# A change to a kernel

A Trainium2 kernel in raw Bass. Each change is traced through the code before it is run; then its result is given, and at the end why.

## The inputs

From the reference program:

~~~python
kernel_name = 'mk_seq_preln_d2_jaxref_r8_110f9f'
~~~

The reference program's inputs, by name, type and shape:

~~~text
L0_attn_hidden_states: float32 [2, 512, 512]
L0_attn_wq: float32 [4096, 512]
L0_attn_wk: float32 [1024, 512]
L0_attn_wv: float32 [1024, 512]
L0_attn_wo: float32 [512, 4096]
L0_ffn_gate_t: int32 [1792, 512]
L0_ffn_up_t: int32 [1792, 512]
L0_ffn_down_t: int32 [512, 1792]
L0_ffn_gate_s: float32 [1792]
L0_ffn_up_s: float32 [1792]
L0_ffn_down_s: float32 [512]
L1_attn_w_qkv: float32 [1536, 512]
L1_attn_b_qkv: float32 [1536]
L1_attn_w_out: float32 [512, 512]
L1_attn_b_out: float32 [512]
L1_ffn_A: float32 [64, 16, 512]
L1_ffn_B: float32 [64, 512, 16]
L1_ffn_Wr: float32 [64, 512]
~~~

## The kernel

This version passes the check below. Parts that the changes do not touch are left out, as marked.

~~~python
from contextlib import ExitStack
import numpy as np
import concourse.bass as bass
from concourse import mybir
P = 128
F32 = mybir.dt.float32
F32R = mybir.dt.float32r
I32 = mybir.dt.int32
ALU = mybir.AluOpType
ACT = mybir.ActivationFunctionType
BATCH, SEQ, D = 2, 512, 512
TOK = BATCH * SEQ
NT = TOK // P
DC = D // P
QT = SEQ // P
HEADS0, KV0, HD0 = 32, 8, 128
PER_KV = HEADS0 // KV0
# ... lines 18 to 29 left out
        self.dram, self.x, self.ident = dram, x, ident
        self.xT_hi, self.xT_lo = xT_hi, xT_lo
        self.ident_in, self.ln_loaded, self.ln_semaphores = ident_in, ln_loaded, ln_semaphores
        self.stats, self.moments = stats, moments
def wait(engine, semaphore, value):
    if isinstance(value, int) and value <= 0:
        return
    engine.wait_ge(semaphore, value)
def product(nc, out, left, right, start, stop):
    nc.tensor.matmul(out, left[0], right[0], start=start, stop=False)
    nc.tensor.matmul(out, left[0], right[1], start=False, stop=False)
    return nc.tensor.matmul(out, left[1], right[0], start=False, stop=stop)
LN_SEMAPHORES = ("stats_done", "moments_done", "var_done", "root_done", "inverse_done", "normal_done",
                 "turned_done", "hi_done", "lo_done")
def take_moments(nc, dve, m, number, t):
    stats_done, moments_done = m.ln_semaphores[:2]
    nc.vector.bn_stats(m.stats[:, t, :], m.x[:, t, :]).then_inc(stats_done, 1)
    dve.wait_ge(stats_done, number * NT + t + 1)
    nc.vector.bn_aggr(m.moments[:, t, :], m.stats[:, t, :]).then_inc(moments_done, 1)
class LayerNorm:
    def __init__(self, nc, m, ctx, number, parts_before, parts, normal, turned, load=None):
# ... lines 51 to 53 left out
        self.shifted, self.deviation, self.inverse = (
            ctx.enter_context(nc.sbuf_tensor(f"ln{number}_{what}", [P, NT], F32)) for what in ("shifted", "deviation", "inverse"))
# ... lines 56 to 70 left out
        at = self.columns(part)
        nc.vector.tensor_scalar(self.shifted[:, at], self.moments[:, at, 1], EPS, None, ALU.add).then_inc(var_done, 1)
    def invert(self, dve, part):
        nc, m, count = self.nc, self.m, self.parts_before + part + 1
        _, _, _, root_done, inverse_done, _, _, _, _ = m.ln_semaphores
        at = self.columns(part)
# ... lines 77 to 107 left out
        at = self.columns(part)
# ... lines 109 to 140 left out
SIDE = {0: "keys", 1: "values", 2: "out", 3: "out", 4: "keys", 5: "values", 6: "out", 7: "out"}
PIECES = [("wk", 0, 1), ("wq", 0, 2), ("wv", 0, 2), ("wq", 1, 3), ("wo", 0, 4), ("wo", 1, 4), ("wo", 2, 5),
# ... lines 143 to 148 left out
OUTPUTS = [x for s in range(GROUP) for x in
           ([(s, "out", 0), (s, "out", 1)] if SIDE[s] == "out" else []) + [(s, "attend", 0)]]
def attention0_phase(nc, m, ctx, block, base, ffn):
    dram = m.dram
    def at(what, shape, offset, dt=F32):
# ... lines 154 to 156 left out
    def sem(what):
        return ctx.enter_context(nc.semaphore(f"a0_{what}"))
    by_cos, by_sin, rotated = (at(what, [P, SEQ], 2048 * w) for w, what in enumerate(("by_cos", "by_sin", "rotated")))
    cos_q, sin_q, cos_k, sin_k = (at(what, [P, SEQ], 6144 + 2048 * w) for w, what in enumerate(("cos_q", "sin_q", "cos_k", "sin_k")))
    values_turned = at("values_turned", [P, SEQ], 14336)
    attended = pair("attended", [P, BATCH, PER_KV, SEQ], 2 * CHUNK, 16384)
    wo = pair("wo", [P, PER_KV, D], 6 * CHUNK, 8192)
    keys = pair("keys", [P, BATCH, SEQ], 8 * CHUNK, 4096)
    values = pair("values", [P, BATCH, QT, HD0], 9 * CHUNK, 4096)
    probsT = pair("probsT", [P, 2, SEQ], 10 * CHUNK, 4096)
    probs = at("probs", [P, 2, SCORE_AT[QT]], 11 * CHUNK)
    wk = pair("wk", [P, DC, HD0], 11 * CHUNK + 10240, 2048)
    wv = pair("wv", [P, DC, HD0], 11 * CHUNK + 14336, 2048)
    small = 11 * CHUNK + 18432
    query = pair("query", [P, 4, SEQ], GATE_AT, 8192)
# ... lines 172 to 174 left out
    wq = pair("wq", [P, PER_KV, DC, HD0], RAW_AT, 8192)
# ... lines 176 to 180 left out
    piece_hi, piece_split = sem("piece_hi"), sem("piece_split")
# ... lines 182 to 189 left out
    attend_made, attended_hi, attended_split = sem("attend_made"), sem("attended_hi"), sem("attended_split")
# ... lines 191 to 203 left out
    def piece_count(g, what, which):
        names = [x[:2] for x in PIECES]
        return len(FIRST_PIECES) + len(PIECES) * g + names.index((what, which)) + 1
# ... lines 207 to 211 left out
        if what in ("keys", "values"):
# ... lines 213 to 223 left out
        at = PROJECTIONS.index((s, what)) - 2
        gb = g if at >= 0 else g - 1
        sb_, before = PROJECTIONS[at]
# ... lines 227 to 233 left out
        at = OUTPUTS.index((s, what, half)) - 2
# ... lines 235 to 251 left out
    def _(sp):
# ... lines 253 to 257 left out
        for c, (what, which) in enumerate(FIRST_PIECES):
# ... lines 259 to 268 left out
        def group(g, last):
            for c, (what, which, _) in enumerate(PIECES):
# ... lines 271 to 273 left out
                done = len([x for x in PIECES[:c] if x[0] == "wo"]) if last else c
# ... lines 275 to 284 left out
    def _(pool):
# ... lines 286 to 325 left out
        for c, (what, which) in enumerate(FIRST_PIECES[:SLOTS]):
# ... lines 327 to 335 left out
        def group(g, last):
            for s in range(GROUP):
# ... lines 338 to 341 left out
                for c, (what, which, step) in enumerate(PIECES):
# ... lines 343 to 347 left out
                    if last:
                        done = len([x for x in PIECES[:c] if x[0] == "wo"])
                        before = (2 if slot == 0 else 1) + len(
                            [x for x in range(c) if (len(FIRST_PIECES) + x) % SLOTS == slot and PIECES[x][0] == "wo"])
                    else:
                        done = c
# ... lines 354 to 364 left out
    def _(pe):
# ... lines 366 to 369 left out
        def make_query(g, s, chunks):
            u = (s + 3) % GROUP
            b, j = u // PER_KV, u % PER_KV
            bank = projection_bank(g, s, "query")
# ... lines 374 to 390 left out
        def make_keys(g, s):
            b = 1 if s < 4 else 0
            bank = projection_bank(g, s, "keys")
# ... lines 394 to 399 left out
        def make_values(g, s):
            b = 1 if s < 4 else 0
            bank = projection_bank(g, s, "values")
            wait_projection_bank(pe, g, s, "values")
            wait(pe, piece_split, weights_ready("wv", 0, g if b else g + 1))
# ... lines 405 to 411 left out
                last = nc.tensor.transpose(ps_proj[:, projection_bank(g, s, "values"), t * P:(t + 1) * P],
                                           values_turned[:, t * P:(t + 1) * P], m.ident[:])
            last.then_inc(values_placed, 1)
        def score(g, s, place):
# ... lines 416 to 420 left out
            if place == 0:
                wait(pe, rotation_split, query_rotation(gu, u))
                if u == 0:
                    wait(pe, rotation_split, rotation(gu - 1, 4, "keys"))
                elif u == PER_KV:
                    wait(pe, rotation_split, rotation(gu, 0, "keys"))
# ... lines 427 to 429 left out
            product(nc, ps_score[:, place % 2, 0:P * (i + 1)], q, k, True, True).then_inc(score_made, 1)
# ... lines 431 to 439 left out
        def attend(g, u, t):
            n = GROUP * g + u
            b = u // PER_KV
            bank = OUTPUTS.index((u, "attend", 0)) % 2
# ... lines 444 to 451 left out
        def make_out(g, s, half):
            b = 1 if s < 4 else 0
            t = 2 * (s % 2) + half
            bank = OUTPUTS.index((s, "out", half)) % 2
            gw = g - 1 if b else g
            wait_output_bank(pe, g, s, "out", half)
            if half == 0 and s in (2, 6):
                wait(pe, attended_split, GROUP * gw + PER_KV * (b + 1))
            for j in range(PER_KV):
                if half == 0 and s in (2, 6):
                    wait(pe, piece_split, weights_ready("wo", j, gw))
                at = slice(t * P, (t + 1) * P)
                last = product(nc, ps_out[:, bank, :], (attended[0][:, b, j, at], attended[1][:, b, j, at]),
                               (wo[0][:, j, :], wo[1][:, j, :]), j == 0, j == PER_KV - 1)
            last.then_inc(out_made, 1)
        def step(g, s):
            n = GROUP * g + s
            if present(g, s, "score"):
                score(g, s, 0)
                score(g, s, 1)
            if present(g, s, "attend"):
                turn(n, s, 0)
                turn(n, s, 1)
            if present(g, s, SIDE[s]):
                if SIDE[s] == "out":
                    make_out(g, s, 0)
                    make_out(g, s, 1)
                elif SIDE[s] == "keys":
                    make_keys(g, s)
                else:
                    make_values(g, s)
            if present(g, s, "score"):
                score(g, s, 2)
                score(g, s, 3)
            if present(g, s, "query"):
                make_query(g, s, [0, 1])
            if SIDE[s] == "values" and present(g, s, "values"):
                place_values(g, s)
            if present(g, s, "attend"):
                attend(g, s, 0)
                turn(n, s, 2)
                attend(g, s, 1)
                turn(n, s, 3)
            if present(g, s, "query"):
                make_query(g, s, [2, 3])
            if present(g, s, "attend"):
                attend(g, s, 2)
                attend(g, s, 3)
# ... lines 500 to 525 left out
    def _(dve):
# ... lines 527 to 538 left out
        def mask(g, s, place):
# ... lines 540 to 555 left out
            nc.vector.tensor_tensor_reduce(
                out=probs[:, slot, at:at + w], in0=src, in1=causal[:, SEQ - w:SEQ], scale=-float(HD0) ** -0.5,
                scalar=-LOWEST, op0=ALU.add, op1=ALU.min, accum_out=least[:, slot, i:i + 1]).then_inc(score_masked, 1)
# ... lines 559 to 564 left out
        def rotate(g, s, what):
            bank = projection_bank(g, s, what)
# ... lines 567 to 576 left out
        def add_out(g, s, h):
            t = (1 if s < 4 else 0) * QT + 2 * (s % 2) + h
            count = out_count(g, s, h)
            dve.wait_ge(out_made, count)
            wait(dve, out_added, count - QT)
            nc.vector.tensor_tensor(m.x[:, t, :], ps_out[:, OUTPUTS.index((s, "out", h)) % 2, :],
                                    m.x[:, t, :], ALU.add).then_inc(out_added, 1)
        def split_values(g, s):
            b = 1 if s < 4 else 0
            dve.wait_ge(values_hi, values_count(g, s))
            nc.vector.tensor_tensor(values[1][:, b], ps_proj[:, projection_bank(g, s, "values"), :].rearrange(
                "p (t d) -> p t d", t=QT), values[0][:, b].bitcast(F32), ALU.subtract).then_inc(values_split, 1)
# ... lines 589 to 591 left out
        def step(g, s):
            n = GROUP * g + s
            if present(g, s, "score"):
                mask(g, s, 0)
                mask(g, s, 1)
            if present(g, s, "attend"):
                split_turned(g, s, 0)
                split_turned(g, s, 1)
            side = SIDE[s] if present(g, s, SIDE[s]) else None
            if side == "out":
                add_out(g, s, 0)
                add_out(g, s, 1)
            if present(g, s, "score"):
                mask(g, s, 2)
                mask(g, s, 3)
            if side == "keys":
                rotate(g, s, "keys")
            if present(g, s, "attend"):
                split_turned(g, s, 2)
            if present(g, s, "score"):
                invert(g, s)
            if present(g, s, "attend"):
                split_turned(g, s, 3)
            if side == "values":
                split_values(g, s)
            if present(g, s, "query"):
                rotate(g, s, "query")
            if present(g, s, "attend"):
                b, j = s // PER_KV, s % PER_KV
                dve.wait_ge(attended_hi, n + 1)
                nc.vector.tensor_tensor(attended[1][:, b, j, :], ps_out[:, OUTPUTS.index((s, "attend", 0)) % 2, :],
                                        attended[0][:, b, j, :].bitcast(F32), ALU.subtract).then_inc(attended_split, 1)
# ... lines 624 to 673 left out
    def _(act):
# ... lines 675 to 701 left out
        def turn_values(g, s):
            act.wait_ge(values_made, values_count(g, s))
            nc.scalar.copy(values_turned[:], ps_proj[:, projection_bank(g, s, "values"), :]).then_inc(values_copied, 1)
# ... lines 705 to 710 left out
        def step(g, s):
            n = GROUP * g + s
            if present(g, s, "attend"):
                round_turned(g, s, 0)
                round_turned(g, s, 1)
            if present(g, s, "score"):
                exponent(g, s, 0)
                exponent(g, s, 1)
            side = SIDE[s] if present(g, s, SIDE[s]) else None
            if side == "values":
                turn_values(g, s)
            if present(*step_before(g, s), "query"):
                round_rotated(*step_before(g, s), "query")
            if present(g, s, "score"):
                exponent(g, s, 2)
                exponent(g, s, 3)
            if present(g, s, "attend"):
                round_turned(g, s, 2)
                round_turned(g, s, 3)
            if side == "values":
                round_values(g, s)
            if present(g, s, "score"):
                slot = (s + 1) % 2
                act.wait_ge(total_inverted, n + 2)
                for i in range(QT):
                    tile = probs[:, slot, SCORE_AT[i]:SCORE_AT[i + 1]]
                    nc.scalar.activation(tile, tile, ACT.Copy, scale=inverse[:, slot, i:i + 1]).then_inc(probs_ready, 1)
            if side == "keys":
                round_rotated(g, s, "keys")
            if present(g, s, "attend"):
                b, j = s // PER_KV, s % PER_KV
                act.wait_ge(attend_made, 4 * n + 4)
                wait(act, out_made, NT * g if b else NT * g - PER_KV)
                nc.scalar.copy(attended[0][:, b, j, :],
                               ps_out[:, OUTPUTS.index((s, "attend", 0)) % 2, :]).then_inc(attended_hi, 1)
# ... lines 746 to 768 left out
class Ffn0:
    def __init__(self, nc, m, ctx, base):
        self.nc, self.m = nc, m
        def at(what, shape, offset, dt=F32):
            return nc.alloc_sbuf_tensor_at(f"f0_{what}", shape, dt, offset=base + offset)
        def sem(what):
            return ctx.enter_context(nc.semaphore(f"f0_{what}"))
# ... lines 776 to 786 left out
        self.ps_gate = ctx.enter_context(nc.psum_tensor("ps_gate", [P, 2, 512], F32))
        self.ps_up = ctx.enter_context(nc.psum_tensor("ps_up", [P, 2, 512], F32))
        self.ps_out = ctx.enter_context(nc.psum_tensor("ps_out", [P, QT, 512], F32))
# ... lines 790 to 793 left out
        self.made, self.silu_done, self.hidden_made = sem("made"), sem("silu_done"), sem("hidden_made")
# ... lines 795 to 817 left out
    def split_hi(self, act, f, k, use):
        for w, hi in enumerate((self.gate[0][:, k], self.up[0][:, k], self.down[0][:, f, :])):
            act.wait_ge(self.raw_in[k][w], 16 * use)
            if w == 0:
                wait(act, self.made, 2 * f - 2)
# ... lines 823 to 828 left out
    def scalar(self, act):
        nc = self.nc
        def chunk(f, k, use, last=False):
            if not last:
                self.split_hi(act, f + 1, 1 - k, use + k)
            for b in range(BATCH):
                q = 2 * f + b
                act.wait_ge(self.columns_copied, f + 1)
                act.wait_ge(self.made, q + 1)
# ... lines 838 to 874 left out
        def chunk(f, k, last=False):
# ... lines 876 to 896 left out
    def add_out(self, dve, t):
# ... lines 898 to 901 left out
        nc.vector.tensor_tensor(m.x[:, t, :], m.x[:, t, :], self.hidden[:, t % 2, :], ALU.add).then_inc(self.out_added, 1)
        dve.wait_ge(self.out_added, t + 1)
        take_moments(nc, dve, m, 2, t)
    def tensor(self, pe, bank_read, reads):
        nc, m, gate, up, down, hidden0 = self.nc, self.m, self.gate, self.up, self.down, self.hidden0
        def make(f, k, b):
# ... lines 908 to 918 left out
            last.then_inc(self.made, 1)
# ... lines 920 to 943 left out
    def second_sequence(self, pe, t, chunks):
        nc, down, hidden1 = self.nc, self.down, self.hidden1
        at = slice((t - QT) * P, (t - QT + 1) * P)
        for f in chunks:
            mm = product(nc, self.out_bank(t), (hidden1[0][:, f, at], hidden1[1][:, f, at]),
# ... lines 949 to 951 left out
            elif t == NT - 1:
                mm.then_inc(self.chunk_free, 1)
CHUNK = 4 * D * 4
GATE_AT = FC * CHUNK
RAW_AT = GATE_AT + 16384
# ... lines 957 to 962 left out
HPC = P // HD1
CHUNKS1 = HEADS1 // HPC
STEPS1 = 2 * HPC
UNITS1 = CHUNKS1 * STEPS1
PAIRS = HPC // 2
# ... lines 968 to 974 stand in the diff
        return nc.alloc_sbuf_tensor_at(f"a1_{what}", shape, dt, offset=base + offset)
    def pair(what, shape, offset, size):
        return at(f"{what}_hi", shape, offset, F32R), at(f"{what}_lo", shape, offset + size, F32R)
    def sem(what):
        return ctx.enter_context(nc.semaphore(f"a1_{what}"))
    stacked_q = at("stacked_q", [P, BATCH, PAIRS, 2, SEQ], 0, F32R)
    stacked_k = at("stacked_k", [P, BATCH, PAIRS, SEQ], 4 * CHUNK, F32R)
    values = at("values", [P, BATCH, QT, HPC, 2, HD1], 6 * CHUNK, F32R)
    values_turned = at("values_turned", [P, SEQ], 7 * CHUNK)
    out_bias = at("out_bias", [P, D], 7 * CHUNK + 2048)
    attended = pair("attended", [P, SEQ], 7 * CHUNK + 4096, 2048)
    probs = at("probs", [P, 4, SCORE_AT[QT]], 8 * CHUNK)
    probsT = pair("probsT", [P, 2, SCORE_AT[QT]], 8 * CHUNK + 20480, 10240)
    wq, wk, wv = (pair(what, [P, DC, P], GATE_AT + 4096 * w, 2048) for w, what in enumerate(("wq", "wk", "wv")))
    wo = pair("wo", [P, D], GATE_AT + 12288, 2048)
# ... lines 990 to 993 left out
    query, keys = pair("query", [P, SEQ], HIDDEN0_AT, 2048), pair("keys", [P, SEQ], HIDDEN0_AT + 4096, 2048)
# ... lines 995 to 997 left out
    bias = at("bias", [P, 3, CHUNKS1], SMALL_AT + 192)
# ... lines 999 to 1002 left out
    ps_score, ps_turn, ps_side = ffn.ps_gate, ffn.ps_out, ffn.ps_out[:, 3, :]
    ps_attend = ffn.ps_up[:, 0, :]
    ps_back = ffn.ps_up[:, 1, :].rearrange("p (t n) -> p t n", t=QT)
    raw_in = [sem(f"{w}_in") for w in ("wq", "wk", "wv", "wo")]
    query_out, keys_out, stacked_q_in, stacked_k_in = sem("query_out"), sem("keys_out"), sem("stacked_q_in"), sem("stacked_k_in")
    bias_in, causal_in, out_bias_in = sem("bias_in"), sem("causal_in"), sem("out_bias_in")
    pick_in, zeros_set, stack_zero = [sem(f"pick_in{b}") for b in range(BATCH)], sem("zeros_set"), sem("stack_zero")
    wait_passed, wait_passed_sp = sem("wait_passed"), sem("wait_passed_sp")
# ... lines 1011 to 1016 stand in the diff
    total_inverted, attend_summed, result_made = sem("total_inverted"), sem("attend_summed"), sem("result_made")
# ... lines 1018 to 1039 stand in the diff
    def period(c, s):
        return 2 * c + {"keys": 1, "values": 1, "spread": 1, "query": 2, "out": -1}[SIDE1[s % 8]] + s // 8
# ... lines 1042 to 1048 stand in the diff
        at = ("wq", "wk", "wv").index(what)
        return at + 1 if isinstance(c, int) and c == 0 else 3 + 4 * (c - 1) + at + 1
    def unit(c, s, ahead):
        c, u = (c, s + ahead) if s + ahead < STEPS1 else (c + 1, s + ahead - STEPS1)
        return (c, u) if not isinstance(c, int) or 0 <= c < CHUNKS1 else None
    def result_period(c, s):
        return 2 * c - 1 + s // 8 if s % 8 == 1 and (not isinstance(c, int) or (1 <= c if s < 8 else 0 <= c < CHUNKS1)) else None
    def each_chunk(engine, step):
        step(-1, STEPS1 - 2)
        step(-1, STEPS1 - 1)
        for s in range(STEPS1):
            step(0, s)
        with engine.Fori(1, CHUNKS1 - 1) as c:
            for s in range(STEPS1):
                step(c, s)
        for s in range(STEPS1):
            step(CHUNKS1 - 1, s)
        for s in range(8):
            step(CHUNKS1, s)
    DMAS_Q, DMAS_K = 6, 4
    spill_q = nc.dram_tensor("a1_spill_q", (BATCH, 2, P, SEQ), F32).ap()
    spill_k = nc.dram_tensor("a1_spill_k", (BATCH, 2, P, SEQ), F32).ap()
# ... lines 1071 to 1073 left out
    def read_back(pool, c, s):
        what, b = SIDE1[s % 8], batch_of(s)
        p = period(c, s)
        wait(pool, score_made, 4 * HPC * (p - 1))
        wait(pool, query_out if what == "query" else keys_out, 2 * 16 * (p + 1))
        pool.sem_inc(wait_passed_pool, 1)
        if what == "query":
            for place, part in enumerate((0, 0, 1)):
                for e in range(2):
                    rows = spill_q[b, part].rearrange("(a e d) n -> e d a n", a=PAIRS, e=2)
                    at = 32 * place + HD1 * e
                    pool.dma_start(stacked_q[at:at + HD1, b, :, e, :], rows[e]).then_inc(stacked_q_in, 16)
        else:
            for place, part in enumerate((0, 1, 0)):
                rows = spill_k[b, part].rearrange("(a r) n -> r a n", a=PAIRS)
                pool.dma_start(stacked_k[32 * place:32 * place + 32, b], rows).then_inc(stacked_k_in, 16)
            pool.dma_start(stacked_k[96:P, b].rearrange("p a n -> p (a n)"),
                             dram["slope"][c if s < 8 else c + 1]).then_inc(stacked_k_in, 16)
    @block.sync
    def _(sp):
# ... lines 1094 to 1100 left out
        def write_out(c, s):
            what, b = SIDE1[s % 8], batch_of(s)
            wait(sp, operand_split, operand_count(c, s))
            sp.sem_inc(wait_passed_sp, 1)
            if what == "query":
                wait(sp, stacked_q_in, 16 * DMAS_Q * (period(c, s) - 1))
            else:
                wait(sp, stacked_k_in, 16 * DMAS_K * (period(c, s) - 1))
            for part in range(2):
                src, dst, done = (query, spill_q, query_out) if what == "query" else (keys, spill_k, keys_out)
                sp.dma_start(dst[b, part], src[part][:].bitcast(F32)).then_inc(done, 16)
        def load(c, what, of):
            w = ("wq", "wk", "wv", "wo").index(what)
            wait(sp, piece_split, piece_count(of - 1, what))
            sp.sem_inc(wait_passed_sp, 1)
            sp.dma_start(raw[:, w, :], dram[what + "1"][of]).then_inc(raw_in[w], 16)
        def chunk(c):
            write_out(c, 0)
            if not isinstance(c, int) or c < CHUNKS1 - 1:
                for what in ("wq", "wk", "wv"):
                    load(c, what, c + 1)
# ... lines 1122 to 1134 stand in the diff
        chunk(CHUNKS1 - 1)
    @block.gpsimd
    def _(pool):
        pool.wait_ge(ffn.weights_split, 3 * FC)
        nc.gpsimd.memset(zeros[:], 0.0).then_inc(zeros_set, 1)
        pool.wait_ge(zeros_set, 1)
        def split(landed, count, what):
            w = ("wq", "wk", "wv", "wo").index(what)
            pair_ = (wq, wk, wv, wo)[w]
            src, zero = raw[:, w, :], zeros[:]
            if what != "wo":
                src, zero = (x.rearrange("p (c n) -> p c n", c=DC) for x in (src, zero))
            pool.wait_ge(raw_in[w], 16 * landed)
            nc.gpsimd.tensor_tensor(pair_[0][:], src, zero, ALU.add).then_inc(piece_hi, 1)
            pool.wait_ge(piece_hi, count)
            nc.gpsimd.tensor_tensor(pair_[1][:], src, pair_[0][:].bitcast(F32), ALU.subtract).then_inc(piece_split, 1)
        def add_out_bias():
            pool.wait_ge(out_bias_in, 16)
            pool.wait_ge(m.ln_semaphores[LN_SEMAPHORES.index("normal_done")], 3 * NT)
            for t in range(NT):
                nc.gpsimd.tensor_tensor(m.x[:, t, :], m.x[:, t, :], out_bias[:], ALU.add).then_inc(bias_added, 1)
        def chunk(c):
            more = not isinstance(c, int) or c < CHUNKS1 - 1
            first = isinstance(c, int) and c == 0
            if first:
# ... lines 1160 to 1177 stand in the diff
            pool.dma_start(stacked_q[96:P, b].rearrange("p a e n -> p (a e n)"),
                           dram["pick"][:, b * 2 * PAIRS * SEQ:(b + 1) * 2 * PAIRS * SEQ]).then_inc(pick_in[b], 16)
            nc.gpsimd.memset(stacked_q[0:96, b].rearrange("p a e n -> p (a e n)").bitcast(F32), 0.0).then_inc(stack_zero, 1)
            pool.wait_ge(stack_zero, b + 1)
        pool.wait_ge(ffn.made, 2 * FC)
# ... lines 1183 to 1221 stand in the diff
                wait(pe, stacked_q_in, 16 * DMAS_Q * (2 * cu + b + 1))
                wait(pe, stacked_k_in, 16 * DMAS_K * (2 * cu + b + 1))
            wait(pe, score_masked, 4 * n + i - 1)
            nc.tensor.matmul(ps_score[:, i % 2, 0:P * (i + 1)], stacked_q[:, b, j // 2, j % 2, i * P:(i + 1) * P],
                             stacked_k[:, b, j // 2, 0:P * (i + 1)], start=True, stop=True).then_inc(score_made, 1)
        def turn(cu, u, t):
            n = STEPS1 * cu + u
# ... lines 1229 to 1231 left out
            for k in ((t,) if t < 2 else (2, 3)):
                for i in range(k, QT):
                    at = SCORE_AT[i] + k * P
                    to = KEY_AT[k] - TURNED_AT[t] + (i - k) * P
                    last = nc.tensor.transpose(ps_turn[:, t, to:to + P], probs[:, u % 4, at:at + P], m.ident[:])
            last.then_inc(turned, 1)
        def attend(cu, u, part):
# ... lines 1239 to 1245 stand in the diff
                last = nc.tensor.matmul(
                    ps_attend[0:2 * HD1, k * P:SEQ], values[:, b, k, j].rearrange("p h d -> p (h d)"),
                    probsT[part][:, u % 2, KEY_AT[k]:KEY_AT[k] + SEQ - k * P],
# ... lines 1249 to 1257 stand in the diff
                wait(pe, result_made, four)
            for t in range(QT):
                last = nc.tensor.transpose(ps_back[:, t], gathered[:, t * P:(t + 1) * P], m.ident[:])
            last.then_inc(gathered_turned, 1)
        def turn_result(p):
            wait(pe, result_made, 2 * p + 2)
            for t in range(QT):
                last = nc.tensor.transpose(ps_back[:, t], result[:, t].rearrange("p j d -> p (j d)"), m.ident[:])
            last.then_inc(result_turned, 1)
        half = FC // 2
        ffn.tensor(pe, bank_read, reads)
        ffn.second_sequence(pe, 4, range(FC))
        ffn.second_sequence(pe, 5, range(half))
# ... lines 1271 to 1283 stand in the diff
                turn(*turning, 0)
                turn(*turning, 1)
            if scoring:
                score(*scoring, 0)
                score(*scoring, 1)
            if turning:
                turn(*turning, 2)
            if attending:
                attend(*attending, 0)
            if scoring:
                score(*scoring, 2)
                score(*scoring, 3)
# ... lines 1296 to 1312 stand in the diff
    @block.vector
    def _(dve):
        ffn.vector(dve)
        for t in range(QT):
# ... lines 1317 to 1327 left out
        def add_bias(c, s):
            what = side(c, s)
            of = c + 1 if what == "query" or s >= 8 else c
            add = bias[:, 0 if what == "query" else 1, bass.ds(of, 1)]
            dve.wait_ge(side_made, side_count(c, s))
            wait(dve, operand_split, operand_count(c, s) - 2)
            if what == "query":
                nc.vector.tensor_scalar(biased_q[:], ps_side, add, None, ALU.add).then_inc(side_read, 1)
            else:
                nc.vector.tensor_scalar(biased_k[:], ps_side, add, None, ALU.add).then_inc(side_read, 1)
# ... lines 1338 to 1352 left out
        def split_turned(cu, u, t):
            at = slice(TURNED_AT[t], TURNED_AT[t] + TURNED_WIDTH[t])
            dve.wait_ge(turned_hi, 3 * (STEPS1 * cu + u) + t + 1)
            nc.vector.tensor_tensor(probsT[1][:, u % 2, at], ps_turn[:, t, 0:TURNED_WIDTH[t]],
                                    probsT[0][:, u % 2, at].bitcast(F32), ALU.subtract).then_inc(turned_split, 1)
        def divide(cu, u):
            half, count = u // 4 % 2, 4 * cu + u // 4 + 1
            wait(dve, gathered_turned, count)
            nc.vector.reciprocal(inverse[:], total[:, half]).then_inc(total_inverted, 1)
            nc.vector.tensor_reduce(summed[:].rearrange("p i j d -> p (i j) d"),
                                    ps_back.rearrange("p i (j h d) -> p (i j) d h", j=4, h=2),
                                    mybir.AxisListType.X, ALU.add).then_inc(attend_summed, 1)
            dve.wait_ge(total_inverted, count)
            dve.wait_ge(attend_summed, count)
            nc.vector.tensor_tensor(result[:, :, 4 * half:4 * half + 4, :], summed[:],
                                    inverse[:].unsqueeze(3).to_broadcast((P, QT, 4, HD1)), ALU.mult).then_inc(result_made, 1)
        def step(c, s):
            scoring, turning = unit(c, s, 3), unit(c, s, 1)
            c1, s1, side1 = earlier(c, s, 1)
            c2, s2, side2 = earlier(c, s, 2)
            last_steps = isinstance(c, int) and c == CHUNKS1
            if s == 5 and unit(c, s, 0):
                wait(dve, attended_split, 2 * c)
                nc.vector.tensor_copy(value_bias[:], bias[:, 2, bass.ds(c, 1)]).then_inc(value_bias_set, 1)
            if s % 4 == 1 and unit(c2, s2, 0):
# ... lines 1378 to 1401 stand in the diff
                mask(*scoring, 1)
            if turning:
                split_turned(*turning, 0)
                split_turned(*turning, 1)
            if side1 == "spread":
                b = batch_of(s1)
                dve.wait_ge(values_hi, period(c1, s1) + 1)
                heads = values[:, b].rearrange("p t j h d -> p (t j) h d")
                nc.vector.tensor_tensor(heads[:, :, 1, :], ps_side.rearrange("p (n d) -> p n d", d=HD1),
                                        heads[:, :, 0, :].bitcast(F32), ALU.subtract).then_inc(side_read, 1)
            if result_period(c1, s1) is not None:
                p = result_period(c1, s1)
                dve.wait_ge(value_bias_set, c1 + 1 if s1 >= 8 else c1)
                dve.wait_ge(attended_hi, p + 1)
                nc.vector.scalar_tensor_tensor(attended[1][:], ps_back.rearrange("p t n -> p (t n)"), value_bias[:],
                                               attended[0][:].bitcast(F32), ALU.add, ALU.subtract).then_inc(attended_split, 1)
            if scoring:
                mask(*scoring, 2)
# ... lines 1420 to 1426 stand in the diff
        norm.shift(dve, 1)
        dve.wait_ge(causal_in, 16)
        step(-1, 13)
# ... lines 1430 to 1436 stand in the diff
        each_chunk(dve, step)
    @block.scalar
    def _(act):
        ffn.scalar(act)
        norm.root(act, 0)
        norm.round(act, 0)
        def exponent(cu, u, i):
            n = STEPS1 * cu + u
            tile = probs[:, u % 4, SCORE_AT[i]:SCORE_AT[i + 1]]
            if i == 0 and u % 4 == 0:
                wait(act, total_inverted, 4 * cu + u // 4 - 1)
# ... lines 1448 to 1450 left out
        def round_turned(cu, u, t):
            n = STEPS1 * cu + u
            at = slice(TURNED_AT[t], TURNED_AT[t] + TURNED_WIDTH[t])
# ... lines 1454 to 1457 left out
        def gather(cu, u):
# ... lines 1459 to 1461 left out
            act.wait_ge(attend_made, STEPS1 * cu + u + 1)
            nc.scalar.copy(gathered[rows], ps_attend[0:2 * HD1]).then_inc(attend_read, 1)
        def round_operand(c, s):
            what = side(c, s)
            src, hi = (biased_q, query[0]) if what == "query" else (biased_k, keys[0])
            wait(act, query_out if what == "query" else keys_out, 2 * 16 * period(c, s))
            act.wait_ge(side_read, side_count(c, s))
            nc.scalar.copy(hi[:], src[:]).then_inc(operand_hi, 1)
        def step(c, s):
            masked, turning = unit(c, s, 2), unit(c, s, 1)
            c1, s1, side1 = earlier(c, s, 1)
            if masked:
                exponent(*masked, 0)
                exponent(*masked, 1)
            if turning:
                for t in range(3):
                    round_turned(*turning, t)
            if side1 == "values":
                act.wait_ge(side_made, side_count(c1, s1))
                nc.scalar.copy(values_turned[:], ps_side).then_inc(side_read, 1)
            elif side1 == "spread":
                act.wait_ge(side_made, side_count(c1, s1))
                heads = values[:, batch_of(s1)].rearrange("p t j h d -> p (t j) h d")
                nc.scalar.copy(heads[:, :, 0, :], ps_side.rearrange("p (n d) -> p n d", d=HD1)).then_inc(values_hi, 1)
            if result_period(c1, s1) is not None:
                act.wait_ge(value_bias_set, c1 + 1 if s1 >= 8 else c1)
                act.wait_ge(result_turned, result_period(c1, s1) + 1)
                nc.scalar.activation(attended[0][:], ps_back.rearrange("p t n -> p (t n)"), ACT.Identity,
                                     bias=value_bias[:]).then_inc(attended_hi, 1)
            if masked:
                exponent(*masked, 2)
                exponent(*masked, 3)
            if unit(c, s, 0):
# ... lines 1495 to 1505 stand in the diff
    dram = m.dram
    with ExitStack() as ctx:
        def sb(what, shape, dt=F32):
            return ctx.enter_context(nc.sbuf_tensor(f"moe_{what}", shape, dt))
        def pair(what, shape):
            return sb(f"{what}_hi", shape, F32R), sb(f"{what}_lo", shape, F32R)
        def sem(what):
            return ctx.enter_context(nc.semaphore(f"moe_{what}"))
        KC = KR // P
        down_raw = sb("down_raw", [P, DC, KR])
        up_raw = sb("up_raw", [P, KC, D])
        router_raw = sb("router_raw", [P, DC, EXPERTS])
        zeros = sb("zeros", [P, D])
        down, up, router = pair("down", [P, DC, KR]), pair("up", [P, KC, D]), pair("router", [P, DC, EXPERTS])
# ... lines 1520 to 1531 left out
        ps_score = ctx.enter_context(nc.psum_tensor("moe_ps_score", [P, 512], F32))
        ps_rank = ctx.enter_context(nc.psum_tensor("moe_ps_rank", [P, 2, 2, 512], F32))
        ps_turn = ctx.enter_context(nc.psum_tensor("moe_ps_turn", [P, 2, 512], F32))
        ps_out = ctx.enter_context(nc.psum_tensor("moe_ps_out", [P, 512], F32))
        router_in, down_in, up_in = sem("router_in"), [sem(f"down_in{i}") for i in range(DC)], [sem(f"up_in{i}") for i in range(2)]
# ... lines 1537 to 1548 left out
        def _(pool):
            nc.gpsimd.memset(zeros[:], 0.0).then_inc(zeros_set, 1)
            pool.wait_ge(zeros_set, 1)
            for k in range(KC):
                if k % 4 == 0:
                    pool.wait_ge(up_in[k // 4], 16)
                nc.gpsimd.tensor_tensor(up[0][:, k, :], up_raw[:, k, :], zeros[:], ALU.add).then_inc(up_hi, 1)
# ... lines 1556 to 1558 left out
        def _(sp):
# ... lines 1560 to 1567 left out
            sp.wait_ge(stored, 16 * NT)
        @block.tensor
        def _(pe):
# ... lines 1571 to 1603 left out
            def make_out(t):
                if t >= 1:
                    pe.wait_ge(added, t)
                for k in range(KC):
                    if k % 4 == 0:
                        pe.wait_ge(turned_split, 2 * t + k // 4 + 1)
                        if t == 0:
                            pe.wait_ge(up_split, k + 4)
                    last = product(nc, ps_out[:], [x[:, t % 2, k, :] for x in ranksT], [x[:, k, :] for x in up], k == 0, k == KC - 1)
                last.then_inc(out_made, 1)
# ... lines 1614 to 1623 left out
        def _(dve):
# ... lines 1625 to 1628 left out
            def pick(t):
# ... lines 1630 to 1645 left out
                nc.vector.tensor_tensor_reduce(out=gated[:, k, :], in0=expd[:, k, :], in1=chosen[:, k, :], scale=1.0, scalar=0.0,
                                               op0=ALU.mult, op1=ALU.add, accum_out=total[:, k:k + 1]).then_inc(gates_made, 1)
# ... lines 1648 to 1668 left out
            for t in range(NT):
# ... lines 1670 to 1680 left out
                nc.vector.tensor_tensor(m.x[:, t, :], ps_out[:], m.x[:, t, :], ALU.add).then_inc(added, 1)
# ... lines 1682 to 1710 left out
def program(nc, dram, out):
    with ExitStack() as ctx:
        def sb(what, shape, dt=F32):
            return ctx.enter_context(nc.sbuf_tensor(what, shape, dt))
        m = Model(dram=dram, x=sb("x", [P, NT, D]), ident=sb("ident", [P, P]),
                  xT_hi=sb("xT_hi", [P, DC, TOK], F32R), xT_lo=sb("xT_lo", [P, DC, TOK], F32R),
                  ident_in=ctx.enter_context(nc.semaphore("ident_in")),
                  ln_loaded=[ctx.enter_context(nc.semaphore(f"ln_loaded{t}")) for t in range(NT)],
                  ln_semaphores=[ctx.enter_context(nc.semaphore(f"ln_{what}")) for what in LN_SEMAPHORES],
                  stats=sb("stats", [P, NT, 6]), moments=sb("moments", [P, NT, 2]))
        with ExitStack() as layers:
            base = nc.sbuf_base
            base += -base % 32
            layers.enter_context(nc.sbuf_tensor("arena", [P, (ARENA + 32) // 4], F32))
# ... lines 1725 to 1791 left out
~~~

## The check

Each version is built for the chip and then run in the instruction-level simulator with its race detector on. The run must end, and the outputs must be finite and agree with the reference within bounds. A version can fail by a data race, a semaphore race, a deadlock, NaN or inf, wrong values, a read of memory that it has not written, or a refusal by the build. The simulator fills memory that was never written with NaN and refuses most reads of bytes that still belong to an earlier tile. The race detector takes semaphore waits and drains, with what follows from them, as order. Queue order serves between TensorE's matmuls and transposes, except in the row-tile case below; on another engine it does not order a compute instruction's write after an earlier compute instruction's read, whatever the distance. It also counts as data races, when nothing orders them, two engines on one PSUM bank and 32-partition quadrant, reads included; two matmuls from different row tiles of one tiling mode into one bank and quadrant; and two Pool instructions in which different Q7 cores both read or both write the same 16 partitions, the cores being counted from each operand's start partition. A wait on an engine's compute instruction covers its earlier compute instructions. Most reads of SBUF or PSUM bytes last written under another tensor's name are refused, padding included.

## Change 1, to the kernel above

~~~diff
--- before.py
+++ after.py
@@ -968,7 +968,8 @@
 TURNED_AT = [0, SEQ, 2 * SEQ - P]
 TURNED_WIDTH = [SEQ, SEQ - P, SEQ - P]
 KEY_AT = [0, SEQ, 2 * SEQ - P, 3 * SEQ - 3 * P]
-SIDE1 = {0: "keys", 1: "values", 2: "spread", 3: "out", 4: "out", 5: "out", 6: "out", 7: "query"}
+SIDE1 = {0: "keys", 2: "values", 3: "spread", 4: "out", 6: "query"}
+BACK1 = (3, 5, 6)
 def ffn0_attention1_phase(nc, m, ctx, block, base, ffn, bank_read, reads):
     dram = m.dram
     def at(what, shape, offset, dt=F32):
@@ -1011,6 +1012,7 @@
     wait_passed_pool = sem("wait_passed_pool")
     piece_hi, piece_split = sem("piece_hi"), sem("piece_split")
     side_made, side_read = sem("side_made"), sem("side_read")
+    back_made, back_read = sem("back_made"), sem("back_read")
     operand_hi, operand_split, values_hi = sem("operand_hi"), sem("operand_split"), sem("values_hi")
     score_made, score_masked, exp_done = sem("score_made"), sem("score_masked"), sem("exp_done")
     turned, turned_hi, turned_split, attend_made = sem("turned"), sem("turned_hi"), sem("turned_split"), sem("attend_made")
@@ -1018,22 +1020,37 @@
     value_bias_set, attended_hi, bias_added = sem("value_bias_set"), sem("attended_hi"), sem("bias_added")
     attend_read, gathered_turned = sem("attend_read"), sem("gathered_turned")
     result_turned, attended_split = sem("result_turned"), sem("attended_split")
+    def out_there(c, s):
+        return not isinstance(c, int) or (1 <= c if s < 8 else 0 <= c < CHUNKS1)
     def side(c, s):
-        what = SIDE1[s % 8]
+        what = SIDE1.get(s % 8)
         if not isinstance(c, int):
             return what
         if what == "out":
-            there = 1 <= c if s < 8 else 0 <= c < CHUNKS1
+            there = out_there(c, s)
         elif what == "query" or s >= 8:
             there = c < CHUNKS1 - 1
         else:
             there = 0 <= c < CHUNKS1
         return what if there else None
+    def back(c, s):
+        return s % 8 in BACK1 and out_there(c, s)
+    def steps_until(c, s):
+        steps = [(-1, k) for k in range(6, STEPS1)] + [(d, k) for d in range(CHUNKS1 + 1) for k in range(8 if d == CHUNKS1 else STEPS1)]
+        return [x for x in steps if x <= (c, s)]
     def side_count(c, s):
         if not isinstance(c, int):
-            return STEPS1 * c + s + 2
-        steps = [(-1, k) for k in range(7, STEPS1)] + [(d, k) for d in range(CHUNKS1 + 1) for k in range(8 if d == CHUNKS1 else STEPS1)]
-        return len([x for x in steps if side(*x) and x <= (c, s)])
+            return 10 * (c - 1) + side_count(1, s)
+        return len([x for x in steps_until(c, s) if side(*x)])
+    def back_count(c, s):
+        if not isinstance(c, int):
+            return 6 * (c - 1) + back_count(1, s)
+        return len([x for x in steps_until(c, s) if back(*x)])
+    def half_made(c, s):
+        c, s = (c, s + 1) if s + 1 < STEPS1 else (c + 1, 0)
+        if isinstance(c, int) and c < 0:
+            return None
+        return (c, s) if side(c, s) in ("keys", "values", "query") else None
     def earlier(c, s, steps):
         c, s = (c, s - steps) if s >= steps else (c - 1, s - steps + STEPS1)
         return c, s, side(c, s)
@@ -1042,7 +1059,7 @@
     def batch_of(s):
         return (1 if SIDE1[s % 8] != "query" else 0) ^ s // 8
     def operand_count(c, s):
-        return 3 + 4 * c + {0: 1, 7: 2, 8: 3, 15: 4}[s]
+        return 3 + 4 * c + {0: 1, 6: 2, 8: 3, 14: 4}[s]
     def piece_count(c, what):
         if what == "wo":
             return 3 + 4 * c + (1 if isinstance(c, int) and c == CHUNKS1 - 1 else 4)
@@ -1122,13 +1139,13 @@
             if not isinstance(c, int) or c > 0:
                 load(c, "wo", c)
             if not isinstance(c, int) or c < CHUNKS1 - 1:
-                for s in (7, 8, 15):
+                for s in (6, 8, 14):
                     write_out(c, s)
-        write_out(-1, 7)
+        write_out(-1, 6)
         write_out(-1, 8)
         sp.wait_ge(ffn.chunk_free, 8)
         sp.dma_start(out_bias[:], dram["out_bias"].to_broadcast((P, D))).then_inc(out_bias_in, 16)
-        write_out(-1, 15)
+        write_out(-1, 14)
         chunk(0)
         with sp.Fori(1, CHUNKS1 - 1) as c:
             chunk(c)
@@ -1160,18 +1177,18 @@
                 read_back(pool, c, 0)
                 add_out_bias()
             if more:
-                wait(pool, side_made, side_count(c - 1, 15))
+                wait(pool, side_made, side_count(c - 1, 14))
                 split(c + 2, piece_count(c + 1, "wq"), "wq")
             if not first:
                 read_back(pool, c, 0)
             if more:
-                for what, s in (("wk", 0), ("wv", 1)):
+                for what, s in (("wk", 0), ("wv", 2)):
                     wait(pool, side_made, side_count(c, s))
                     split(c + 2, piece_count(c + 1, what), what)
-            wait(pool, side_made, side_count(c, 6))
+            wait(pool, back_made, back_count(c, 6))
             split(c + 1, piece_count(c, "wo"), "wo")
             if more:
-                for s in (7, 8, 15):
+                for s in (6, 8, 14):
                     read_back(pool, c, s)
         def prepare(b):
             pool.wait_ge(ffn.chunk_free, 2 * b + 2)
@@ -1183,39 +1200,47 @@
         for what in ("wq", "wk", "wv"):
             split(1, piece_count(0, what), what)
         prepare(0)
-        read_back(pool, -1, 7)
+        read_back(pool, -1, 6)
         pool.wait_ge(ffn.chunk_free, 5)
         read_back(pool, -1, 8)
         prepare(1)
-        read_back(pool, -1, 15)
+        read_back(pool, -1, 14)
         chunk(0)
         with pool.Fori(1, CHUNKS1 - 1) as c:
             chunk(c)
         chunk(CHUNKS1 - 1)
     @block.tensor
     def _(pe):
-        def side_work(c, s):
+        def project(c, s, halves):
             what, b = side(c, s), batch_of(s)
-            if what in ("query", "keys", "values"):
-                w = {"query": wq, "keys": wk, "values": wv}[what]
+            if 0 in halves:
                 of = c + 1 if what == "query" or s >= 8 else c
                 wait(pe, piece_split, piece_count(of, {"query": "wq", "keys": "wk", "values": "wv"}[what]))
-            elif what == "out":
-                wait(pe, attended_split, period(c, s) + 1)
-                wait(pe, piece_split, piece_count(c if s >= 8 else c - 1, "wo"))
+                wait(pe, side_read, side_count(c, s) - 1)
+            w = {"query": wq, "keys": wk, "values": wv}[what]
+            at = slice(b * SEQ, (b + 1) * SEQ)
+            for k in [2 * h + e for h in halves for e in range(2)]:
+                last = product(nc, ps_side, [x[:, k, :] for x in w], (m.xT_hi[:, k, at], m.xT_lo[:, k, at]), k == 0, k == DC - 1)
+            if 1 in halves:
+                last.then_inc(side_made, 1)
+        def spread(c, s):
             wait(pe, side_read, side_count(c, s) - 1)
-            at = slice(b * SEQ, (b + 1) * SEQ)
-            if what in ("query", "keys", "values"):
-                for k in range(DC):
-                    last = product(nc, ps_side, [x[:, k, :] for x in w],
-                                   (m.xT_hi[:, k, at], m.xT_lo[:, k, at]), k == 0, k == DC - 1)
-            elif what == "spread":
-                for t in range(QT):
-                    last = nc.tensor.transpose(ps_side[:, t * P:(t + 1) * P], values_turned[:, t * P:(t + 1) * P], m.ident[:])
+            for t in range(QT):
+                last = nc.tensor.transpose(ps_side[:, t * P:(t + 1) * P], values_turned[:, t * P:(t + 1) * P], m.ident[:])
+            last.then_inc(side_made, 1)
+        def make_out(c, s):
+            t = s % 8 - 3
+            wait(pe, attended_split, 2 * c + s // 8)
+            wait(pe, piece_split, piece_count(c if s >= 8 else c - 1, "wo"))
+            if back(c, s):
+                wait(pe, back_read, back_count(c, s) - 1)
+                if s % 8 == 5 and unit(c, s - 2, 0):
+                    wait(pe, attend_summed, 4 * c + 2 * (s // 8) + 1)
+                bank, done = ffn.ps_up[:, 1, :], back_made
             else:
-                t = s % 8 - 3
-                last = product(nc, ps_side, [x[:, t * P:(t + 1) * P] for x in attended], [x[:] for x in wo], True, True)
-            last.then_inc(side_made, 1)
+                wait(pe, side_read, side_count(c, s) - 1)
+                bank, done = ps_side, side_made
+            product(nc, bank, [x[:, t * P:(t + 1) * P] for x in attended], [x[:] for x in wo], True, True).then_inc(done, 1)
         def score(cu, u, i):
             n, b, j = STEPS1 * cu + u, u // HPC, u % HPC
             if i == 0 and j == 0:
@@ -1239,7 +1264,7 @@
             n, b, j = STEPS1 * cu + u, u // HPC, u % HPC
             if part == 0:
                 if j == 0:
-                    wait(pe, side_read, side_count(cu, 2) if b else side_count(cu - 1, 10))
+                    wait(pe, side_read, side_count(cu, 3) if b else side_count(cu - 1, 11))
                 wait(pe, attend_read, n)
                 wait(pe, turned_split, 3 * n + 3)
             for k in range(QT):
@@ -1249,9 +1274,10 @@
                     start=part == 0 and k == 0, stop=part == 1 and k == QT - 1)
             if part == 1:
                 last.then_inc(attend_made, 1)
-        def turn_gathered(cu, u):
+        def turn_gathered(cu, u, c, s):
             four = 4 * cu + u // 4
             wait(pe, attend_read, STEPS1 * cu + u + 1)
+            wait(pe, back_read, back_count(c, s))
             if u // 4 % 2 == 0:
                 wait(pe, attended_split, 2 * cu + u // HPC)
             else:
@@ -1271,13 +1297,13 @@
         norm.turn(pe, 0)
         ffn.second_sequence(pe, 5, range(half, FC))
         norm.ready(pe, 0)
-        side_work(-1, 7)
+        project(-1, 6, [0, 1])
         ffn.second_sequence(pe, 6, range(half))
-        side_work(-1, 8)
+        project(-1, 8, [0, 1])
         ffn.second_sequence(pe, 7, range(half))
         ffn.second_sequence(pe, 6, range(half, FC))
         ffn.second_sequence(pe, 7, range(half, FC))
-        side_work(-1, 9)
+        project(-1, 10, [0, 1])
         def step(c, s):
             scoring, turning, attending = unit(c, s, 3), unit(c, s, 1), unit(c, s, 0)
             if turning:
@@ -1296,17 +1322,23 @@
             if attending:
                 attend(*attending, 1)
             if s % 4 == 0 and unit(*earlier(c, s, 1)[:2], 0):
-                turn_gathered(*earlier(c, s, 1)[:2])
+                turn_gathered(*earlier(c, s, 1)[:2], c, s)
             if result_period(c, s) is not None:
                 turn_result(result_period(c, s))
             if isinstance(c, int) and (c, s) == (-1, STEPS1 - 2):
                 norm.ready(pe, 1)
-            if side(c, s):
-                side_work(c, s)
+            if s % 8 in (3, 4, 5, 6) and out_there(c, s):
+                make_out(c, s)
+            if side(c, s) in ("keys", "values", "query"):
+                project(c, s, [0, 1] if isinstance(c, int) and c < 0 else [1])
+            elif side(c, s) == "spread":
+                spread(c, s)
+            if half_made(c, s):
+                project(*half_made(c, s), [0])
         pe.wait_ge(pick_in[0], 16)
         pe.wait_ge(ffn.out_scaled, 6)
         step(-1, 13)
-        side_work(-1, 10)
+        spread(-1, 11)
         norm.turn(pe, 1)
         pe.wait_ge(pick_in[1], 16)
         each_chunk(pe, step)
@@ -1378,24 +1410,28 @@
                 divide(c2, s2)
             if side1 in ("query", "keys"):
                 add_bias(c1, s1)
-            elif side1 == "out":
-                t = QT * batch_of(s1) + s1 % 8 - 3
-                dve.wait_ge(side_made, side_count(c1, s1))
+            elif s1 % 8 in (3, 4, 5, 6) and out_there(c1, s1):
+                t = QT * (1 - s1 // 8) + s1 % 8 - 3
+                if back(c1, s1):
+                    bank, made, read, count = ffn.ps_up[:, 1, :], back_made, back_read, back_count(c1, s1)
+                else:
+                    bank, made, read, count = ps_side, side_made, side_read, side_count(c1, s1)
+                dve.wait_ge(made, count)
                 if isinstance(c1, int) and c1 == 0 and s1 == 11:
                     dve.wait_ge(bias_added, NT)
-                wait(dve, side_read, side_count(c1, s1) - 1)
-                nc.vector.tensor_tensor(m.x[:, t, :], ps_side, m.x[:, t, :], ALU.add).then_inc(side_read, 1)
+                wait(dve, read, count - 1)
+                nc.vector.tensor_tensor(m.x[:, t, :], bank, m.x[:, t, :], ALU.add).then_inc(read, 1)
                 if last_steps:
-                    dve.wait_ge(side_read, side_count(c1, s1))
+                    dve.wait_ge(read, count)
                     take_moments(nc, dve, m, 3, t)
             elif last_steps and s == 0:
-                dve.wait_ge(side_read, side_count(CHUNKS1 - 1, 14))
+                dve.wait_ge(side_read, side_count(CHUNKS1 - 1, 12))
+                dve.wait_ge(back_read, back_count(CHUNKS1 - 1, 14))
                 for t in range(QT):
                     take_moments(nc, dve, m, 3, t)
-            at_once = isinstance(c, int) and c < 0
-            if at_once and side1 in ("query", "keys"):
+            if side1 in ("query", "keys") and isinstance(c1, int) and c1 < 0:
                 split_operand(c1, s1)
-            if not at_once and side2 in ("query", "keys"):
+            if side2 in ("query", "keys") and not (isinstance(c2, int) and c2 < 0):
                 split_operand(c2, s2)
             if scoring:
                 mask(*scoring, 0)
@@ -1420,7 +1456,7 @@
                 mask(*scoring, 3)
             if turning:
                 split_turned(*turning, 2)
-        step(-1, 8)
+        step(-1, 7)
         step(-1, 9)
         ffn.add_out(dve, 6)
         ffn.add_out(dve, 7)
@@ -1430,7 +1466,7 @@
         norm.invert(dve, 1)
         for t in range(QT, NT):
             norm.normalise(dve, t)
-        step(-1, 11)
+        step(-1, 12)
         for t in range(QT, NT):
             norm.split(dve, t)
         norm.normal_free(dve, 1)
@@ -1495,11 +1531,11 @@
                 gather(c, s)
             if side1 in ("query", "keys"):
                 round_operand(c1, s1)
-        step(-1, 8)
+        step(-1, 7)
         step(-1, 9)
         norm.root(act, 1)
-        step(-1, 10)
         step(-1, 11)
+        step(-1, 12)
         norm.round(act, 1)
         each_chunk(act, step)
 def moe_phase(nc, m, out):
~~~

### Trace

1. Hunks in order.
 - `SIDE1` is re-spaced: keys 0, values 2, spread 3, out 4, query 6. `BACK1 = (3, 5, 6)` is new.
 - Semaphores `back_made`, `back_read` are added.
 - `out_there`, `back`, `steps_until`, `back_count`, `half_made` are new; `side` and `side_count` change.
 - `operand_count` is re-keyed to 0, 6, 8, 14.
 - SP: `write_out` steps become 6, 8, 14.
 - Pool: waits move to (c-1,14), (c,0), (c,2), and to `back_made` for wo; `read_back` moves to 6, 8, 14.
 - PE: `side_work` splits into `project` (in halves), `spread` and `make_out`, the last writing `ps_side` (ps_out bank 3) or ps_up bank 1.
 - `attend` waits on spread at 3 and 11; `turn_gathered` also waits on `back_read`.
 - PE prologue and `step` are rearranged.
 - DVE: output adds read one of two banks; the moments waits change; the early split is keyed on c1.
 - DVE and ACT prologues are renumbered.

2. Counts. From (-1,6), side uses are 6, 8, 10, 11, 14, so 1 to 5. Chunk 0 has 0, 2, 3, 6, 8, 10, 11, 12, 14: nine, because `out_there(0,4)` is false. Middle chunks have ten side uses and six back uses, matching `10 * (c - 1)` and `6 * (c - 1)`.
 Does a symbolic c-1 equal to 0 go wrong? `side_count(1,3) - 10` = 7, but the true (0,3) is 8. That would be wrong for s below 4. The symbolic c-1 calls use s = 14 (Pool), 11 (`attend`), and 14 or 15 through `earlier`. (1,14) gives 24 - 10 = 14, and the true (0,14) is 5 + 9 = 14. For back, `back_count(1,14) - 6` = 9 - 6 = 3, also true. The bad argument is never passed.

3. Half projections. `half_made` at s = 15 gives (c+1,0), with `side_count` 10*c + 15, the true count. Step (-1,15) makes half 0 of (0,0); `step(0,0)` does `[1]`; (0,15) hands (1,0) to the loop; the last trip hands (CHUNKS1-1,0) to the int step. At (CHUNKS1-1,5), (…,7), (…,9), (…,13) and (…,15) `side` gives None, so no half is left open. Before chunk 0 `half_made` returns None and `project(c, s, [0, 1])` does both.
 Could something write bank 3 between the halves? Half 0 of query is issued at the end of step 5; in step 6 `make_out` has s%8 = 6, a back step, so it writes ps_up bank 1. Steps 0 and 2 have no output. Turns use ps_out banks 0 to 2, scores ps_gate. The Trainium skill says a first matmul clears bits only over its own bank and quadrants, so the pending sum keeps accumulating.

4. Weights. wq(c+1) is split after `side_made` (c-1,14), the last reader of wq(c); its first reader is half 0 of (c,6), which waits `piece_split`. wk goes from (c,0) to (c,8), wv from (c,2) to (c,10). `side_made` is attached only in half 1, so neither half is overtaken.
 wo(c-1) is read at (c,3) to (c,6), the side output at 4 included. Pool waits `back_count(c, 6)`, whose producer follows that matmul on the in-order PE queue, and a wait on it covers the earlier one. At c = 0 the count is 0 and no earlier wo exists.

5. ps_up bank 1 over eight steps: gathered 0, result 1, out 3, gathered 4, out 5, out 6.
 - Result at 1 waits `result_made` 2p+2 = 4c at s = 1, after DVE's summing read of gathered.
 - Out 3 waits `attended_split` 2c + s//8. Result period 2c-1+s//8 posts exactly that, and DVE's read itself waited `attended_hi`, covering ACT's read.
 - Gathered 4 waits `back_read, back_count(c, s)`, including out 3.
 - Out 5 needs DVE finished with gathered u = 3, count 4c+1; the wait gives `4 * c + 2 * (s // 8) + 1`. At 13, u = 11 gives 4c+3, equal.
 - Out 6 waits out 5's `back_read`; gathered at the next 0 waits out 6's.
 In chunk CHUNKS1, unit (CHUNKS1,3) is None, so no gathered at 4 and no summed wait at 5; `back_read` still orders those outputs. At c = 0 the first output is 11. No pair of engines is left unordered on the bank.

6. ps_side. Query/keys are read by DVE, values by ACT, spread by ACT then DVE after `values_hi`, out 4 by DVE. `side_read` comes from both engines, but every PE use waits `side_count - 1`, so increments follow one another. Half 0 takes that same wait. `back_read` has only DVE as producer.

7. Does the prologue still pair and terminate? PE makes 6, 8, 10, then step 13, then spread 11. DVE runs 7 (add 6, split at once), 9 (add 8), 13, then 12 (spread). ACT runs 7, 9, 11 (copy values 10), 12 (spread 11). Step 13 of DVE, with the masks, precedes step 12, as PE's order needs.
 The added early split is riskier: DVE step (-1,15) splits (-1,14) before masking unit 2. It waits ACT's `operand_hi`, posted at the end of ACT step 15. ACT first exponentiates unit 1 (masked in DVE step 14) and rounds the three turns of unit 0. PE issues turn 2 before `score(*scoring, 2)`, which is the call that needs DVE's new mask. ACT therefore reaches `round_operand`, and the cycle does not close. The wait lines inside `turn` and `split_operand` are left out.

8. Steady-state waiting. Half 0 of query at the end of step 5 needs out 4, added in DVE step 5 before its masks. Out 5 needs DVE's divide of u = 3 in that step, fed by gathered at PE step 4. Spread 3 needs ACT's copy in step 3, after turns already issued. Half 0 of (c,8) at the end of 7 needs `add_bias` of 6 in DVE step 7. Pool's wo split waits PE step 6, while wq, wk, wv precede it in Pool order. Each arrow runs to earlier work.

9. Operands. `operand_count` gives (-1,6) 1, (-1,8) 2, (-1,14) 3, (0,0) 4, (0,6) 5. Biased buffers alternate q, k, so `operand_count - 2` names the prior user. Splits occur at 8, 10, 0, 2 in that order. Period values keep their s//8 meaning, so `read_back` and `write_out` counts hold: query (c,14) has period 2c+3 and feeds score (c+1,8), which asks for 2(c+1)+2 = p+1.

10. Values. Spread (c,3) fills batch 1; its prior readers (c-1,8..15) are earlier on PE than the `side_made` ACT awaits. `attend` (c,8) waits `side_count(cu, 3)`, posted after `values_hi`. Batch 0 likewise through (cu-1,11). `values_turned` is recopied only after spread preceded the next values product on PE.

11. Output adds. t = 0..3 for s 11..14 and 4..7 for 3..6. Each wait on `count - 1` covers the same t a chunk earlier. `bias_added` is waited at s1 = 11, ahead of the rest on DVE. At (CHUNKS1,0) both side 12 and back 14 are waited before t 0..3 statistics; s1 = 3..6 continue t 4..7, so moment counts stay in order. Step (CHUNKS1,7) exists and adds out 6. The add takes one PSUM tensor input of [P,512], within the Trainium skill's limit. `batch_of` is reached only with keys present in `SIDE1` on printed lines.

12. Weighing: no printed line yields a fault. The riskiest new access is output 5 over gathered in ps_up bank 1, closed by `wait(pe, attend_summed, 4 * c + 2 * (s // 8) + 1)`; next is the early split, closed by turn 2 preceding score 2. What remains is lines left out and the two extra semaphores, whose total cannot be formed. A pass is expected.

Verdict before the run: it passes the check (chance of passing: 83 in 100).

### Result

The version deadlocked.

~~~text
DeadlockException: Deadlock detected!
simulate(): machine quiescent with 8 timeline(s) still parked — deadlock:
  Core 0: PE waits for DVE, DVE waits for PE.
  The program has branches, so an instruction said to be still to come may never run.
  Core 0: PE is stuck at I-13249 (FusedRegOps, just before kernel.py:1286): a1_back_read (Sem196) is 2 and must be >= 3. DVE I-9619 (TensorTensor, kernel.py:1423) would add 1, but comes 80 instructions after I-9461, where DVE is stuck; 12 more instructions would add to it.
  Core 0: DVE is stuck at I-9461 (Reciprocal, kernel.py:1393): a1_gathered_turned (Sem214) is 3 and must be >= 4. PE I-6976 (Matmult, kernel.py:1286) would add 1, but comes 4 instructions after I-13249, where PE is stuck; 8 more instructions would add to it.
  Core 0: SP is stuck at I-5237 (EventSemaphore, just before kernel.py:1128): a1_operand_split (Sem198) is 7 and must be >= 8. DVE I-9412 (TensorTensor, kernel.py:1373) adds 1 on each pass of its loop, and DVE is stuck in that loop at I-9461; 5 more instructions would add to it.
  Core 0: ACT is stuck at I-11167 (EventSemaphore, just before kernel.py:1499): a1_gathered_turned (Sem214) is 3 and must be >= 4. PE I-6976 (Matmult, kernel.py:1286) would add 1, but comes 4 instructions after I-13249, where PE is stuck; 8 more instructions would add to it.
  Core 0: PL is stuck at I-5446 (TensorTensor, kernel.py:1165): a1_wq_in (Sem173) is 3
~~~

## Trying a fix

PE asks `a1_back_read` for 3 and finds 2; DVE's `Reciprocal` asks `a1_gathered_turned` for 4 and finds 3. At (1,0) `back_count` counts outputs 11, 13 and 14 of chunk 0. In DVE step (0,15), `side1` is "query", because `SIDE1` now puts the query at s % 8 = 6, where output 6 or 14 also falls. `add_bias` takes the branch and the new `elif s1 % 8 in (3, 4, 5, 6)` is skipped, so output 14 is never added. PE then waits in `turn_gathered` before the fourth gathered transpose, and `divide` waits for that. The Pool line is cut. A repair has to run both the bias add and the output add; lowering the count would lose output. PE already tests the two separately, and no other printed branch hides one.

~~~diff
--- before.py
+++ after.py
@@ -1411,5 +1411,5 @@
             if side1 in ("query", "keys"):
                 add_bias(c1, s1)
-            elif s1 % 8 in (3, 4, 5, 6) and out_there(c1, s1):
+            if s1 % 8 in (3, 4, 5, 6) and out_there(c1, s1):
                 t = QT * (1 - s1 // 8) + s1 % 8 - 3
                 if back(c1, s1):
~~~

DVE steps 7 and 15 now read the query projection and then add output 6 or 14, so `back_read` reaches 3 before PE's (1,0) and gains six per middle chunk. Both producers stand in the preceding PE step, and the final moments branch still runs at s = 0, where s1 = 15. The deadlock hid everything after chunk 0: a race or count in the loop or the last chunk may still show, some of it resting on left-out lines. Chance of passing: 86 in 100.

The patched version passed the check.

The run confirms that separating the branches ends the deadlock and that the counts in the loop and the last chunk hold in the simulator; the patched version was not run on a chip. The patch cures the fault: the missing output adds now run. It adds no wait and gives up no part of the change.

## Why change 1 failed

The rule comes from the code: an `elif` branch runs only when the test above it fails, and a count function that ignores that test promises increments nobody posts. Before the change `SIDE1` gave each step one kind of work, so the bias add and the output add never fell on the same step. A chip would hang too: the code leaves an unsatisfiable wait, a cause the Trainium skill's page "Debugging Trainium Hangs" names.

The trace in hindsight. Step 5 went wrong at "Out 6 waits out 5's `back_read`; gathered at the next 0 waits out 6's." It took the count from `back_count` and never checked that DVE posts an increment for output 6 or 14 while a query exists. Step 11's "t = 0..3 for s 11..14 and 4..7 for 3..6" names the right tile for each step, but the step takes every one of these adds as made, and that is false: DVE skips the adds of s1 = 14 and 6 in every chunk that has a query there. The step followed output 6 only in chunk CHUNKS1, where `side` returns None and the `elif` is reached; it ran no trip with s1 = 6 or 14 in an earlier chunk.

Step 8's "Each arrow runs to earlier work" holds for the arrows it lists, but it lists none from the gathered turn at step 0 to the add of output 14, the one that fails. Step 12's finding of no fault is false. The numbers of step 2 recount correctly; its back counts are what PE demands, not what DVE delivered before the patch.

The diff showed it: `if side1 in ("query", "keys"):` directly above the `elif`, with `6: "query"` and `BACK1 = (3, 5, 6)`.

To carry over. When a change lets one step carry two kinds of work that a table used to keep apart, run every engine's `if`/`elif` chain for the shared step in a middle trip, and match each increment a count function promises to a branch that is taken.
